# Attention phase: numerator, denominator and gating work re-divided among GpSimd, ScalarE and VectorE, with the key stage moved one trip earlier

A Trainium2 kernel in raw Bass, reviewed for correctness before it was run.

## The reference

~~~python
import numpy as np
import jax
import jax.numpy as jnp
def _softmax(x, axis=-1):
    return jax.nn.softmax(x, axis=axis)
def _gelu(x):
    return jax.nn.gelu(x, approximate=True)
def _silu(x):
    return jax.nn.silu(x)
def _sigmoid(x):
    return jax.nn.sigmoid(x)
def _layernorm(x, axis=-1, eps=1e-05):
    m = jnp.mean(x, axis=axis, keepdims=True)
    v = jnp.var(x, axis=axis, keepdims=True)
    return (x - m) / jnp.sqrt(v + eps)
def _scatter_add(tgt, idx, src, axis=0):
    return tgt.at[idx].add(src)
def _segment_sum(src, seg, n):
    return jax.ops.segment_sum(src, seg, n)
kernel_name = 'mk_macaron_d1_jaxref_r8_ae8249'
def setup_inputs(seed: int=0):
    np.random.seed(seed)
    _w = jnp.asarray
    def _L0_attn_setup():
        import jax, jax.numpy as jnp
        import numpy as np
        B, L, H, U = (4, 512, 128, 128)
        key = jax.random.key(seed)
        k0, k1, k2, k3 = jax.random.split(key, 4)
        inputs = jax.random.normal(k0, (B, L, H), dtype=jnp.float32)
        W_rkv = jax.random.normal(k1, (H, 3 * U), dtype=jnp.float32) / np.sqrt(H)
        b_rkv = jnp.zeros((3 * U,), dtype=jnp.float32)
        W_o = jax.random.normal(k2, (U, H), dtype=jnp.float32) / np.sqrt(U)
        b_o = jnp.zeros((H,), dtype=jnp.float32)
        r_min, r_max = (0.9, 0.999)
        u = jax.random.uniform(k3, (U,), dtype=jnp.float32)
        nu_log = jnp.log(-0.5 * jnp.log(u * (r_max ** 2 - r_min ** 2) + r_min ** 2))
        gamma_log = jnp.zeros((U,), dtype=jnp.float32)
        return {'inputs': inputs, 'W_rkv': W_rkv, 'b_rkv': b_rkv, 'W_o': W_o, 'b_o': b_o, 'nu_log': nu_log, 'gamma_log': gamma_log}
    _L0_attn_in = _L0_attn_setup()
    def _L0_ffn_setup():
        import jax, jax.numpy as jnp
        import numpy as np
        EPS = 1e-06
        N_EXPERTS = 8
        def _rms_norm(x, scale, eps=EPS):
            mean_sq = jnp.mean(x.astype(jnp.float32) ** 2, axis=-1, keepdims=True)
            s = scale.astype(jnp.float32) * jax.lax.rsqrt(mean_sq + eps)
            return x * s.astype(x.dtype)
        def _dist2(x, y):
            nx = jnp.sum(x ** 2, axis=-1)[..., :, None]
            ny = jnp.sum(y ** 2, axis=-1)[..., None, :]
            return nx + ny - 2.0 * (x @ y.T)
        key = jax.random.key(seed)
        ks = jax.random.split(key, 5)
        dim, hidden, E = (128, 256, N_EXPERTS)
        x = jax.random.normal(ks[0], (4, 256, dim), dtype=jnp.float32)
        scale = jnp.ones((dim,), dtype=jnp.float32)
        centroids = jax.random.normal(ks[1], (E, dim), dtype=jnp.float32)
        up_w = jax.random.normal(ks[2], (E, dim, hidden * 2), dtype=jnp.float32) * dim ** (-0.5)
        down_w = jax.random.normal(ks[3], (E, hidden, dim), dtype=jnp.float32) * hidden ** (-0.5)
        return {'x': x, 'scale': scale, 'centroids': centroids, 'up_w': up_w, 'down_w': down_w}
    _L0_ffn_in = _L0_ffn_setup()
    _d = {'L0_attn_inputs': _L0_attn_in['inputs'], 'L0_attn_W_rkv': _L0_attn_in['W_rkv'], 'L0_attn_b_rkv': _L0_attn_in['b_rkv'], 'L0_attn_W_o': _L0_attn_in['W_o'], 'L0_attn_b_o': _L0_attn_in['b_o'], 'L0_attn_nu_log': _L0_attn_in['nu_log'], 'L0_attn_gamma_log': _L0_attn_in['gamma_log'], 'L0_ffn_scale': _L0_ffn_in['scale'], 'L0_ffn_centroids': _L0_ffn_in['centroids'], 'L0_ffn_up_w': _L0_ffn_in['up_w'], 'L0_ffn_down_w': _L0_ffn_in['down_w']}
    _x0 = _d['L0_attn_inputs']
    _d['L0_attn_inputs'] = jax.random.normal(jax.random.fold_in(jax.random.key(seed), 1), (8, 512, 128), dtype=_x0.dtype)
    del _x0
    return _d
def reference(L0_attn_inputs, L0_attn_W_rkv, L0_attn_b_rkv, L0_attn_W_o, L0_attn_b_o, L0_attn_nu_log, L0_attn_gamma_log, L0_ffn_scale, L0_ffn_centroids, L0_ffn_up_w, L0_ffn_down_w):
    def _L0_attn_ref(inputs, W_rkv, b_rkv, W_o, b_o, nu_log, gamma_log):
        import jax, jax.numpy as jnp
        import numpy as np
        B, L, H, U = (4, 512, 128, 128)
        rkv = jnp.einsum('blh,hu->blu', inputs, W_rkv) + b_rkv
        r, k, v = jnp.split(rkv, 3, axis=-1)
        r = jax.nn.sigmoid(r)
        k = jnp.exp(k)
        kv = k * v
        u = jnp.concatenate([kv, k], axis=-1)
        nu = jnp.exp(jnp.concatenate([nu_log, nu_log]))
        gamma = jnp.exp(nu_log + gamma_log) - 1.0
        lam = jnp.exp(-nu)
        a = jnp.broadcast_to(lam, u.shape)
        def combine(c1, c2):
            a1, x1 = c1
            a2, x2 = c2
            return (a1 * a2, x1 * a2 + x2)
        _, y = jax.lax.associative_scan(combine, (a, u), axis=1)
        u1, u2 = jnp.split(y, 2, axis=-1)
        x = (u1 + gamma * kv) / (u2 + gamma * k + 1e-06) * r
        return jnp.einsum('blu,uh->blh', x, W_o) + b_o
    def _L0_ffn_ref(x, scale, centroids, up_w, down_w):
        import jax, jax.numpy as jnp
        import numpy as np
        EPS = 1e-06
        N_EXPERTS = 8
        def _rms_norm(x, scale, eps=EPS):
            mean_sq = jnp.mean(x.astype(jnp.float32) ** 2, axis=-1, keepdims=True)
            s = scale.astype(jnp.float32) * jax.lax.rsqrt(mean_sq + eps)
            return x * s.astype(x.dtype)
        def _dist2(x, y):
            nx = jnp.sum(x ** 2, axis=-1)[..., :, None]
            ny = jnp.sum(y ** 2, axis=-1)[..., None, :]
            return nx + ny - 2.0 * (x @ y.T)
        skip = x
        xn = _rms_norm(x, scale)
        ids = jnp.argmin(_dist2(xn, centroids), axis=-1)
        out = jnp.zeros_like(x)
        for e in range(N_EXPERTS):
            h = jnp.einsum('bsd,dh->bsh', xn, up_w[e])
            a, g = jnp.split(h, 2, axis=-1)
            y = jnp.einsum('bsh,hd->bsd', a * jax.nn.silu(g), down_w[e])
            out = jnp.where((ids == e)[..., None], y, out)
        return out + skip
    x = L0_attn_inputs
    x = x + 0.5 * _L0_ffn_ref(_layernorm(x, axis=-1), L0_ffn_scale, L0_ffn_centroids, L0_ffn_up_w, L0_ffn_down_w)
    x = x + _L0_attn_ref(_layernorm(x, axis=-1), L0_attn_W_rkv, L0_attn_b_rkv, L0_attn_W_o, L0_attn_b_o, L0_attn_nu_log, L0_attn_gamma_log)
    x = x + 0.5 * _L0_ffn_ref(_layernorm(x, axis=-1), L0_ffn_scale, L0_ffn_centroids, L0_ffn_up_w, L0_ffn_down_w)
    return x
_drawn_inputs = setup_inputs
def setup_inputs(seed=0):
    import zlib
    import numpy as np
    out = dict(_drawn_inputs(seed))
    spreads = {'L0_attn_b_rkv': (0.0, 0.1),
     'L0_attn_b_o': (0.0, 0.1),
     'L0_attn_gamma_log': (0.0, 2.0),
     'L0_ffn_scale': (1.0, 0.2)}
    factors = {}
    for name, (base, spread) in spreads.items():
        noise = np.random.default_rng([zlib.crc32(name.encode()), seed]).standard_normal(out[name].shape)
        drawn = base * np.exp(spread * noise) if base else spread * noise
        out[name] = jnp.asarray(drawn.astype(out[name].dtype))
    for name, factor in factors.items():
        out[name] = (out[name] * factor).astype(out[name].dtype)
    return out
~~~

## The kernel before

This version passed the check below.

Parts that the change does not touch are left out, as marked.

~~~python
import concourse.bass as bass
import numpy as np
from concourse import mybir
from contextlib import ExitStack
F32 = mybir.dt.float32
F32R = mybir.dt.float32r
BF16 = mybir.dt.bfloat16
I32 = mybir.dt.int32
ALU = mybir.AluOpType
ACT = mybir.ActivationFunctionType
AX = mybir.AxisListType
P = 128
B, L, D = 8, 512, 128
E, HID = 8, 256
TOKENS = B * L
TILES = TOKENS // P
BT = L // P
SLOT_TILES = TILES + E - 1
FFNS = 2
LN_EPS, RMS_EPS, DEN_EPS = 1e-5, 1e-6, 1e-6
ROUND = 1.5 * 2.0 ** 23
GATHER_BUFS = 7
DVE_SUMS = 2
XT_BUFS = 3
HT_BUFS = 4
Y_AHEAD = 2
DOWN_LAG = 4
HID_BUFS = 3
OUT_GROUP = 3
OUT_BUFS = 2 * OUT_GROUP
OUT_GROUPS = SLOT_TILES // OUT_GROUP
X_GROUPS = 4
X_TILES = TILES // X_GROUPS
DEPTH = 4
ROW_GROUPS = 2
ROW_TILES = TILES // ROW_GROUPS
ROW_BATCHES = B // ROW_GROUPS
UP_CHUNKS = 4
UP_CHUNK = E * 2 * HID // UP_CHUNKS
ROW_W = 144
ALPHA, BETA, TOKEN = D, D + 1, D + 2
GROUPS2 = ((0, 2), (2, 4), (4, 6), (6, 7), (7, 8))
LOAD_TILES = 3
LOADS = SLOT_TILES // LOAD_TILES
class Counter:
    def __init__(self, engine, sem):
        self.engine, self.sem, self.n = engine, sem, 0
    def mark(self, instruction):
        instruction.then_inc(self.sem, 1)
        self.n += 1
        return self.n
    def after(self, n):
        self.engine.wait_ge(self.sem, n)
def macaron(nc, x_in, w_rkv, b_rkv, w_o, b_o, nu_log, gamma_log, ffn_scale, centroids, up_w, down_w, out):
    xn_dram = nc.dram_tensor("xn_scratch", (TOKENS, D), F32, kind="Internal").ap()
    slot_dram = nc.dram_tensor("slot_scratch", (SLOT_TILES * P, ROW_W), F32, kind="Internal").ap()
    y_dram = nc.dram_tensor("y_scratch", (SLOT_TILES * P, D), F32, kind="Internal").ap()
    x_tiles = x_in.rearrange("b (t p) d -> p (b t) d", p=P)
    out_rows = out.rearrange("b l d -> (b l) d")
    xn_tiles = xn_dram.rearrange("(t p) d -> p t d", p=P)
    slot_tiles = slot_dram.rearrange("(t p) w -> p t w", p=P)
    y_tiles = y_dram.rearrange("(t p) d -> p t d", p=P)
    with ExitStack() as ctx:
        def sb(name, shape, dt=F32):
            return ctx.enter_context(nc.sbuf_tensor(name, shape, dt))
        def pb(name):
            return ctx.enter_context(nc.psum_tensor(name, [P, 512], F32))
        def sem(name):
            return ctx.enter_context(nc.semaphore(name))
# ... lines 70 to 103 left out
        lam = sb("lam", [P, 1])
        gamma = sb("gamma", [P, 1])
        neg_br = sb("neg_br", [P, 1])
        col_tmp = sb("col_tmp", [P, 2])
        lam_row = sb("lam_row", [P, L])
        ident = sb("ident", [P, P])
        ones_f = sb("ones_f", [P, TILES * E])
# ... lines 111 to 177 left out
        def slot_rows(f, j):
            return slot_rows2[:, j, 0:D] if f else gathered[:, j % GATHER_BUFS, :]
        def out_buf(j):
            full = TILES * ROW_W // D
            return out_rows2[:, j, :] if j < full else out_rest[:, j - full, :]
        xa = sb("xa", [P, 2, BT, D])
        xa_t = sb("xa_t", [D, 2, L])
        ex_r = sb("ex_r", [P, L])
        ex_r1 = up_raw[:, 0:2, :]
        ex_k = up_raw[:, 2:4, :]
        gk = up_raw[:, 4:6, :]
        kv = sb("kv", [P, L])
        u_kv = sb("u_kv", [P, 2, L])
        u_k = up_raw[:, 6:8, :]
        num = sb("num", [P, 2, L])
        den = sb("den", [P, L])
        den_r = sb("den_r", [P, 2, L])
        att_mem = down_raw[:, :, :, :].rearrange("p e c d -> p (e c d)").rearrange("p (i k l) -> p i k l", i=2, k=2)
        inv, gate_t = att_mem[:, 0, :, :], att_mem[:, 1, :, :]
        tr = [pb(f"tr{i}") for i in range(2)]
        up_ps = [pb(f"up_ps{i}") for i in range(2)]
# ... lines 199 to 201 left out
        score_ps = [[y_ps[0]] * 2 + [up_ps[0]] * 2 + [up_ps[1]] * 2 + [ht_ps[0], ht_ps[1]],
                    [y_ps[0]] * 4 + [up_ps[0]] * 2 + [up_ps[1], y_ps[1]]]
        rank2_ps = [(y_ps[0] if g < 2 else ht_ps[0])[:, TILES * E:2 * TILES * E] for g in range(len(GROUPS2))]
        count2_ps = [a[:, TILES * E // 2:TILES * E // 2 + E] for a in rank2_ps]
        r_ps, k_ps, v_ps, att_ps = up_ps[0], up_ps[1], (ht_ps[0], rank_ps), ht_ps[1]
# ... lines 207 to 271 left out
        rkv_done = sem("rkv_done")
        ex_k_ready = sem("ex_k_ready")
        rk_read = sem("rk_read")
        ex_ready = sem("ex_ready")
        kv_ready = sem("kv_ready")
        u_k_ready = sem("u_k_ready")
        u_kv_ready = sem("u_kv_ready")
        gkv_ready = sem("gkv_ready")
        num_ready = sem("num_ready")
        den_ready = sem("den_ready")
        inv_ready = sem("inv_ready")
        gate_ready = sem("gate_ready")
        att_done = sem("att_done")
        x1_ready = sem("x1_ready")
        x2_ready = sem("x2_ready")
        out_stored = sem("out_stored")
        def xn_written(engine, f, b):
            if f == 0:
                engine.wait_ge(xn_act_ready, b + 1)
                engine.wait_ge(xn_pool_ready, b + 1)
            else:
                engine.wait_ge(xn_act_ready, B + b + 1)
        def tile_here(engine, f, j):
            if f:
                engine.wait_ge(slots_loaded[j // LOAD_TILES], 16)
            else:
                engine.wait_ge(tile_gathered[j % GATHER_BUFS], 16 * (j // GATHER_BUFS + 1))
        block = ctx.enter_context(nc.Block())
# ... lines 300 to 333 left out
        def _(pool):
# ... lines 335 to 349 left out
            step.mark(pool.iota(iota_part[:, :], [[0, 1]], base=1, channel_multiplier=1, **low))
            step.mark(pool.iota(iota_tok_tile[:, :], [[P, TILES]], base=0, channel_multiplier=0, **low))
            step.mark(pool.iota(rank_code[:, :, :], [[-1, E], [0, TILES]], base=E, channel_multiplier=0, **low))
            step.mark(pool.iota(iota_j[:, :], [[0, 1]], base=0, channel_multiplier=1, **low))
            step.mark(pool.memset(tile_part[:, :], 1.0 / P))
            step.after(step.mark(pool.memset(empty_row[:, :], 0.0)))
            pool.memset(empty_row[:, TOKEN:TOKEN + 1].bitcast(I32), TOKENS).then_inc(rows_filled, 1)
            for b in range(B):
                g, i0 = b // ROW_BATCHES, BT * (b % ROW_BATCHES)
                pool.wait_ge(rows_ready, g + 1)
                r = first_rows[g]
                for i in range(2, BT):
                    last = pool.tensor_scalar(xn[:, BT * b + i, :], x[:, BT * b + i, :], r["val"][:, 1, i0 + i:i0 + i + 1],
                                              r["bias"][:, 1, i0 + i:i0 + i + 1], ALU.mult, ALU.add)
                last.then_inc(xn_pool_ready, 1)
            def gather_x(j):
                pool.indirect_dma_start(gathered[:, j % GATHER_BUFS, :], None, xn_dram,
                                        bass.IndirectOffsetOnAxis(ap=src_tok[:, j:j + 1], axis=0)
                                        ).then_inc(tile_gathered[j % GATHER_BUFS], 16)
            def scatter_rows(b):
                g = [b0 <= b < b1 for b0, b1 in GROUPS2].index(True)
                pool.wait_ge(pos2_ready, g + 1)
                xn_written(pool, 1, b)
                pool.wait_ge(ab_ready, 2 * (b + 1))
                for t in range(BT * b, BT * (b + 1)):
                    pool.indirect_dma_start(slot_dram, bass.IndirectOffsetOnAxis(ap=pos2[:, t:t + 1], axis=0),
                                            rows_out[:, t, :], None).then_inc(scattered, 16)
            def gather_y(t):
                pool.indirect_dma_start(xn[:, t, :], None, y_dram,
                                        bass.IndirectOffsetOnAxis(ap=pos_i[:, t:t + 1], axis=0)
                                        ).then_inc(y_gathered[t // BT], 16)
            def scatter_out(j):
                pool.wait_ge(y_ready, SLOT_TILES + j + 1)
                token = slot_rows2[:, j, TOKEN:TOKEN + 1].bitcast(I32)
                pool.indirect_dma_start(out_rows, bass.IndirectOffsetOnAxis(ap=token, axis=0),
                                        out_buf(j), None, bounds_check=TOKENS - 1,
                                        oob_is_err=False).then_inc(out_stored, 16)
            def denominator(b):
                pool.wait_ge(u_k_ready, b + 1)
                pool.wait_ge(ex_ready, b + 1)
                step.after(step.mark(pool.tensor_tensor(den[:, :], u_k[:, b % 2, :], gk[:, b % 2, :], ALU.add)))
                if b >= 2:
                    pool.wait_ge(inv_ready, b - 1)
                pool.tensor_tensor(den_r[:, b % 2, :], den[:, :], ex_r1[:, b % 2, :], ALU.mult).then_inc(den_ready, 1)
            def gated(b):
                if b < DVE_SUMS:
                    pool.wait_ge(num_ready, b + 1)
                else:
                    pool.wait_ge(gkv_ready, b - DVE_SUMS + 1)
                    pool.wait_ge(u_kv_ready, b + 1)
                    step.after(step.mark(pool.tensor_tensor(num[:, b % 2, :], num[:, b % 2, :], u_kv[:, b % 2, :], ALU.add)))
                pool.wait_ge(inv_ready, b + 1)
                if b >= 2:
                    pool.wait_ge(att_done, b - 1)
                pool.tensor_tensor(gate_t[:, b % 2, :], num[:, b % 2, :], inv[:, b % 2, :], ALU.mult).then_inc(gate_ready, 1)
            pool.wait_ge(route_ready, 1)
            pool.wait_ge(xn_stored, 16 * B)
            for j in range(SLOT_TILES):
                if j >= GATHER_BUFS:
                    pool.wait_ge(xt_transposed, j - GATHER_BUFS + 1)
                gather_x(j)
            pool.memset(rows_out[:, :, TOKEN + 1:ROW_W], 0.0).then_inc(tokens_filled, 1)
            pool.iota(rows_out[:, :, TOKEN:TOKEN + 1].bitcast(I32), [[P, TILES]], base=0, channel_multiplier=1).then_inc(tokens_filled, 1)
            for s in range(2):
                pool.wait_ge(y_stored[s], 16 * sum(1 for g in range(OUT_GROUPS) if g % 2 == s))
            for t in range(Y_AHEAD * BT):
                gather_y(t)
            for i in range(B + 2):
                if 2 <= i < B + 2:
                    denominator(i - 2)
                if i + Y_AHEAD < B:
                    for t in range(BT * (i + Y_AHEAD), BT * (i + Y_AHEAD + 1)):
                        gather_y(t)
                if 2 <= i < B + 2:
                    gated(i - 2)
                if i == B - 1:
                    pool.wait_ge(prefilled, 16)
                    pool.wait_ge(tokens_filled, 2)
                if i >= B - 1:
                    scatter_rows(i - B + 1)
            for b in range(3, B):
                scatter_rows(b)
            for j in range(SLOT_TILES):
                pool.wait_ge(slots_loaded[j // LOAD_TILES], 16)
                scatter_out(j)
        @block.scalar
        def _(act):
            step = Counter(act, act_step)
            act.preload_act_table_set("natural_log_exp_and_others")
            def columns():
                act.wait_ge(cols_loaded, 16 * 5)
                a = step.mark(nc.scalar.activation(col_tmp[:, 0:1], nu_c, ACT.Exp))
                nc.scalar.activation(col_tmp[:, 1:2], nu_c, ACT.Exp, bias=gam_c).then_inc(act_setup, 1)
                step.after(a)
                nc.scalar.activation(lam[:, :], col_tmp[:, 0:1], ACT.Exp, scale=-1.0).then_inc(act_setup, 1)
                nc.scalar.mul(neg_br[:, :], br_c, -1.0).then_inc(act_setup, 1)
            def transposed_copy(f, b):
                n = B * f + b
                act.wait_ge(xn_transposed, n + 1)
                if n >= 2:
                    act.wait_ge(scored, n - 1)
                nc.scalar.copy(xn_t[:, n % 2, :], (tr[1] if f else tr[n % 2])[:, :]).then_inc(xn_t_ready, 1)
            def base(t):
                b = t // BT
                xn_written(act, 0, b)
                last = nc.scalar.activation(x[:, t, :], x[:, t, :], ACT.Identity,
                                            bias=base_b[:, t:t + 1], scale=base_s[:, t:t + 1])
                if t % BT == BT - 1:
                    last.then_inc(base_ready, 1)
            def base_rows(j):
                act.wait_ge(slots_loaded[j // LOAD_TILES], 16)
                row = slot_rows2[:, j, :]
# ... lines 462 to 471 left out
            def experts(f):
# ... lines 473 to 493 left out
                for j in range(SLOT_TILES + 2):
# ... lines 495 to 498 left out
                    if j >= 2:
                        h_copy(j - 2)
                    if f == 0 and j < TILES:
                        base(j)
                    if f == 1 and j < SLOT_TILES:
                        base_rows(j)
            def normalise_first(b):
# ... lines 506 to 545 left out
            act.preload_act_table_set("natural_log_exp_and_others")
            def keys(b):
                act.wait_ge(rkv_done, 3 * b + 1)
                if b >= 2:
                    act.wait_ge(kv_ready, b - 1)
                    act.wait_ge(u_k_ready, b - 1)
                    act.wait_ge(den_ready, b - 1)
                nc.scalar.activation(ex_k[:, b % 2, :], k_ps[:, :], ACT.Exp, bias=bk_c).then_inc(ex_k_ready, 1)
                act.wait_ge(rkv_done, 3 * b + 3)
                if b >= 1:
                    act.wait_ge(ex_ready, b)
                nc.scalar.activation(ex_r[:, :], r_ps[:, :], ACT.Exp, bias=neg_br[:, :], scale=-1.0).then_inc(rk_read, 1)
            def keys_rest(b):
                act.wait_ge(ex_k_ready, b + 1)
                nc.scalar.activation(gk[:, b % 2, :], ex_k[:, b % 2, :], ACT.Identity, bias=den_eps[:, :], scale=gamma[:, :])
                act.wait_ge(rk_read, b + 1)
                nc.scalar.activation(ex_r1[:, b % 2, :], ex_r[:, :], ACT.Identity, bias=1.0).then_inc(ex_ready, 1)
            def normalise(i):
                if i < B:
                    r = rows[i % 2]
                    act.wait_ge(rows_ready, ROW_GROUPS + i + 1)
                    if i >= 2:
                        act.wait_ge(xa_transposed, i - 1)
                    for t in range(BT):
                        last = nc.scalar.activation(xa[:, i % 2, t, :], x[:, BT * i + t, :], ACT.Identity,
                                                    bias=r["bias"][:, 0, t:t + 1], scale=r["val"][:, 0, t:t + 1])
                    last.then_inc(xa_ready, 1)
            def gamma_kv(b):
                act.wait_ge(kv_ready, b + 1)
                if b >= 2:
                    act.wait_ge(gate_ready, b - 1)
                nc.scalar.activation(num[:, b % 2, :], kv[:, :], ACT.Copy, scale=gamma[:, :]).then_inc(gkv_ready, 1)
            def normalise_ffn(i):
                if DEPTH <= i < DEPTH + B:
                    r = rows[i % 2]
                    act.wait_ge(rows_ready, ROW_GROUPS + i + 1)
                    b = i - DEPTH
                    for t in range(BT):
                        last = nc.scalar.activation(rows_out[:, BT * b + t, 0:D], x[:, BT * b + t, :], ACT.Identity,
                                                    bias=r["bias"][:, 2, t:t + 1], scale=r["val"][:, 2, t:t + 1])
                    last.then_inc(xn_act_ready, 1)
            for i in range(B + DEPTH):
                seed(ROW_GROUPS + i, rows[i % 2])
                if i > 0:
                    normalise_ffn(i - 1)
                normalise(i)
                if DVE_SUMS + 2 <= i < B + 2:
                    gamma_kv(i - 2)
                if 1 <= i <= B:
                    keys(i - 1)
                if i < B:
                    act.wait_ge(xa_transposed, i + 1)
                    if i >= 2:
                        act.wait_ge(rkv_done, 3 * (i - 1))
                    nc.scalar.copy(xa_t[:, i % 2, :], tr[0][:, :]).then_inc(xa_t_ready, 1)
                if 1 <= i <= B:
                    keys_rest(i - 1)
                if 3 <= i < B + 3:
                    transposed_copy(1, i - 3)
            normalise_ffn(B + DEPTH - 1)
            act.preload_act_table_set("silu_and_others")
            experts(1)
        @block.vector
        def _(dve):
            step = Counter(dve, dve_step)
            v = nc.vector
            def row_moments(r, k, i, t):
                return v.bn_stats(r["stats"][:, k, i, :], x[:, t, :])
            def rows_1(r, after):
                s = r["stats"]
                if after is not None:
                    step.after(after)
                step.mark(v.tensor_tensor(r["mean"][:, :, :], s[:, :, :, 1], s[:, :, :, 4], ALU.add))
                step.mark(v.tensor_tensor(r["diff"][:, :, :], s[:, :, :, 1], s[:, :, :, 4], ALU.subtract))
                return step.mark(v.tensor_tensor(r["var"][:, :, :], s[:, :, :, 2], s[:, :, :, 5], ALU.add))
            def rows_2(r, after):
                step.after(after)
                step.mark(v.tensor_scalar(r["mean"][:, :, :], r["mean"][:, :, :], 0.5, None, ALU.mult))
                return step.mark(v.scalar_tensor_tensor(r["diff"][:, :, :], r["diff"][:, :, :], 0.25, r["diff"][:, :, :],
                                                        ALU.mult, ALU.mult))
            def rows_3(r, after):
                step.after(after)
                return step.mark(v.scalar_tensor_tensor(r["var"][:, :, :], r["var"][:, :, :], 1.0 / D, r["diff"][:, :, :],
                                                        ALU.mult, ALU.add))
            def rows_4(r, after):
                step.after(after)
                return step.mark(v.tensor_scalar(r["arg"][:, 0:r["kinds"], :], r["var"][:, :, :], LN_EPS, None, ALU.add))
            def rows_5(r, after):
                k = r["kinds"]
                step.after(after)
                v.scalar_tensor_tensor(r["arg"][:, k, :], r["arg"][:, k - 1, :], RMS_EPS, r["var"][:, k - 1, :],
                                       ALU.mult, ALU.add).then_inc(args_ready, 1)
            def rows_6(n, r):
                dve.wait_ge(seed_ready, n + 1)
# ... lines 640 to 648 left out
            def rows_9(r, t0, after):
                k, n = r["kinds"], r["n"]
                step.after(after)
                if k > 1:
                    step.mark(v.scalar_tensor_tensor(r["bias"][:, 0, :], r["mean"][:, 0, :], -1.0, r["val"][:, 0, :],
                                                     ALU.mult, ALU.mult))
                if k > 1 and t0 is not None:
                    step.mark(v.tensor_scalar(alpha_a[:, :], r["val"][:, 1, :], 0.5, 1.0, ALU.mult, ALU.add))
                    ab = step.mark(v.tensor_tensor(alpha_b[:, :], r["arg"][:, 2, :], r["val"][:, 2, :], ALU.mult))
                    v.tensor_copy(rows_out[:, t0:t0 + n, BETA:BETA + 1], r["mean"][:, 1, :].unsqueeze(2)).then_inc(ab_ready, 1)
                elif t0 is not None:
                    step.mark(v.tensor_scalar(base_s[:, t0:t0 + n], r["val"][:, k - 1, :], 0.5, 1.0, ALU.mult, ALU.add))
                    step.mark(v.scalar_tensor_tensor(base_b[:, t0:t0 + n], r["mean"][:, k - 1, :], -0.5,
                                                     r["val"][:, k - 1, :], ALU.mult, ALU.mult))
                v.scalar_tensor_tensor(r["bias"][:, k, :], r["mean"][:, k - 1, :], -1.0, r["val"][:, k, :],
                                       ALU.mult, ALU.mult).then_inc(rows_ready, 1)
                if k > 1 and t0 is not None:
                    step.after(ab)
                    v.tensor_tensor(rows_out[:, t0:t0 + n, ALPHA:ALPHA + 1], alpha_a[:, :].unsqueeze(2),
                                    alpha_b[:, :].unsqueeze(2), ALU.mult).then_inc(ab_ready, 1)
            by_token = "p e t -> p t e"
            def choose(f, b0, b1):
                t0, n = BT * b0, BT * (b1 - b0)
                here = (slice(None), slice(None), slice(t0, t0 + n))
                near = best[:, t0:t0 + n]
                wide = near.unsqueeze(1).to_broadcast([P, E, n])
                dve.wait_ge(scored, B * f + b1)
                near_ps = score_ps[f][b0][:, t0 * E:(t0 + n) * E].rearrange("p (t e) -> p t e", e=E)
                for b in range(b0, b1):
                    r, i0 = (rows[(b + DEPTH) % 2], 0) if f else (first_rows[b // ROW_BATCHES], BT * (b % ROW_BATCHES))
                    if f == 0 and b > b0:
                        continue
                    m = BT if f else n
                    part = slice(BT * (b - b0), BT * (b - b0) + m)
                    val = r["val"][:, r["kinds"], i0:i0 + m].unsqueeze(2).to_broadcast([P, m, E])
# ... lines 684 to 708 left out
            def place(g):
# ... lines 710 to 735 left out
                part = step.mark(v.scalar_tensor_tensor(over, over, float(P), wide(lead_step[:, g, :]), ALU.mult, ALU.mult))
                if not last:
                    step.mark(v.scalar_tensor_tensor(lead_sel[:, g, :], n_new[:, g, :], 0.0, lead_step[:, g, :], ALU.is_gt, ALU.mult))
                step.after(part)
                dve.wait_ge(ranks2_read, g + 1)
                part = step.mark(v.tensor_tensor(at, at, over, ALU.add))
                if not last:
                    step.mark(v.scalar_tensor_tensor(room[:, g + 1, :], n_tiles[:, g + 1, :], float(P), count[:, g + 1, :],
                                                     ALU.mult, ALU.subtract))
                step.after(part)
                part = step.mark(v.tensor_tensor(at, at, onehot[:, :, tokens], ALU.mult))
                if not last:
                    step.mark(v.tensor_tensor(lead_old[:, g + 1, :], lead_old[:, g, :], lead_sel[:, g, :], ALU.add))
                step.after(part)
                part = step.mark(v.tensor_reduce(pos[:, tokens], at.rearrange(by_token), axis=AX.X, op=ALU.add))
                step.after(part)
                v.tensor_copy(pos2[:, tokens], pos[:, tokens]).then_inc(pos2_ready, 1)
                if not last:
                    step.mark(v.scalar_tensor_tensor(offset[:, g + 1, :], lead_old[:, g + 1, :], float(P), count[:, g + 1, :],
                                                     ALU.mult, ALU.add))
            def experts_of_slots():
# ... lines 757 to 759 left out
                step.after(step.mark(v.tensor_reduce(exp2_f[:, :], started[:, :, :].rearrange("p g e -> p (g e)"), axis=AX.X, op=ALU.add)))
                v.tensor_scalar(exp2_i[:, :], exp2_f[:, :], float(E - 1), None, ALU.min).then_inc(experts_ready, 1)
            def up_low(c):
                dve.wait_ge(up_hi_ready, c + 1)
                at = slice(UP_CHUNK * c, UP_CHUNK * (c + 1))
                v.tensor_tensor(up_lo[:, at], up_flat[:, at], up_hi[:, at].bitcast(F32), ALU.subtract).then_inc(up_lo_ready, 1)
            def route(f):
# ... lines 767 to 811 left out
                step.after(step.mark(v.tensor_reduce(exp_f[:, :], past[:, :, :], axis=AX.X, op=ALU.add)))
                v.tensor_scalar(exp_i[:, :], exp_f[:, :], float(E - 1), None, ALU.min).then_inc(experts_ready, 1)
            def experts(f):
                def x_lo(j):
# ... lines 816 to 826 left out
                def y_copy(j):
# ... lines 828 to 833 left out
                    g = j // OUT_GROUP
                    if j % OUT_GROUP == 0 and g >= 2:
                        dve.wait_ge(y_stored[g % 2], 16 * (g // 2))
                    s = OUT_GROUP * (g % 2) + j % OUT_GROUP
# ... lines 838 to 859 left out
            def decay_row():
                dve.wait_ge(act_setup, 3)
                step.mark(v.tensor_scalar(gamma[:, :], col_tmp[:, 1:2], -1.0, None, ALU.add))
                step.mark(v.tensor_scalar(lam_row[:, 0:TILES * E], ones_f[:, :], lam[:, :], None, ALU.mult))
                step.mark(v.tensor_scalar(lam_row[:, TILES * E:L], ones_f[:, 0:L - TILES * E], lam[:, :], None, ALU.mult))
            def first_moments(g, i):
                t = ROW_TILES * g + i
# ... lines 867 to 908 left out
            for b0, b1 in ((0, 2), (2, 4), (4, 6), (6, 7), (7, 8)):
                choose(0, b0, b1)
                if b1 in (6, 7):
                    up_low(b1 - 6)
            route(0)
            experts(0)
            decay_row()
            first_room()
            dve.wait_ge(attw_loaded, 16 * (2 + BT))
            step.mark(v.tensor_copy(ones_r[:, :], ones_f[0:1, 0:P]))
            part = step.mark(v.tensor_copy(bo_hi[:, :], bo_row[:, :]))
            step.after(part)
            v.tensor_tensor(bo_lo[:, :], bo_row[:, :], bo_hi[:, :].bitcast(F32), ALU.subtract).then_inc(dve_setup, 1)
            xv = x[:, :, :].rearrange("p t d -> p (t d)")
            yv = xn[:, :, :].rearrange("p t d -> p (t d)")
            moments = Counter(dve, moments_ready)
            def attention_moments(b, tiles):
                if tiles[0] == 0:
                    rows_b = slice(L * b, L * (b + 1))
                    dve.wait_ge(y_gathered[b], 16 * BT)
                    dve.wait_ge(base_ready, b + 1)
                    v.tensor_tensor(xv[:, rows_b], xv[:, rows_b], yv[:, rows_b], ALU.add).then_inc(x1_ready, 1)
                    dve.wait_ge(x1_ready, b + 1)
                for t in tiles:
                    moments.mark(row_moments(rows[b % 2], 0, t, BT * b + t))
            for i in range(B + DEPTH):
                r = rows[i % 2]
                s = i - 2 if 2 <= i < B + 2 else None
                o = i - 3 if 3 <= i < B + 3 else None
                if i == 0:
                    attention_moments(0, range(BT))
                between = [t for t in range(BT)] if 3 <= i < B - 1 else []
                def next_moment():
                    if between:
                        attention_moments(i + 1, [between.pop(0)])
                if s is not None:
                    k = ex_k[:, s % 2, :]
                    dve.wait_ge(ex_k_ready, s + 1)
                    if s >= 2:
                        dve.wait_ge(den_ready, s - 1)
                    v.tensor_tensor_scan(u_k[:, s % 2, :], lam_row[:, :], k, 0.0, ALU.mult, ALU.add).then_inc(u_k_ready, 1)
                moments.after(moments.n)
                a = rows_1(r, None)
                if s is not None:
                    dve.wait_ge(rkv_done, 3 * s + 2)
                    if s > DVE_SUMS:
                        dve.wait_ge(gkv_ready, s - DVE_SUMS)
                    v.scalar_tensor_tensor(kv[:, :], v_ps[s % 2][:, :], bv_c, k, ALU.add, ALU.mult).then_inc(kv_ready, 1)
                a = rows_2(r, a)
                if s is not None:
                    dve.wait_ge(kv_ready, s + 1)
                    if s >= 2:
                        dve.wait_ge(gate_ready, s - 1)
                    v.tensor_tensor_scan(u_kv[:, s % 2, :], lam_row[:, :], kv[:, :], 0.0, ALU.mult, ALU.add).then_inc(u_kv_ready, 1)
                a = rows_3(r, a)
                next_moment()
                a = rows_4(r, a)
                next_moment()
                if s is not None and s < DVE_SUMS:
                    dve.wait_ge(u_kv_ready, s + 1)
                    if s >= 2:
                        dve.wait_ge(gate_ready, s - 1)
                    v.scalar_tensor_tensor(num[:, s % 2, :], kv[:, :], gamma[:, :], u_kv[:, s % 2, :],
                                           ALU.mult, ALU.add).then_inc(num_ready, 1)
                rows_5(r, a)
                if o is not None:
                    xb = xv[:, L * o:L * (o + 1)]
                    dve.wait_ge(att_done, o + 1)
                    dve.wait_ge(xa_ready, o + 1)
                    v.tensor_tensor(xb, xb, att_ps[:, :], ALU.add).then_inc(x2_ready, 1)
                a = rows_6(ROW_GROUPS + i, r)
                if o is not None:
                    nxt = rows[(i + 1) % 2]
                    dve.wait_ge(x2_ready, o + 1)
                    for t in range(BT):
                        moments.mark(row_moments(nxt, 1, t, BT * o + t))
                a = rows_7(r, a)
                next_moment()
                a = rows_8(r, a)
                next_moment()
                rows_9(r, BT * (i - DEPTH) if i >= DEPTH else None, a)
                if s is not None:
                    if s >= 2:
                        dve.wait_ge(gate_ready, s - 1)
                    dve.wait_ge(den_ready, s + 1)
                    v.reciprocal(inv[:, s % 2, :], den_r[:, s % 2, :]).then_inc(inv_ready, 1)
                if i < 3:
                    attention_moments(i + 1, range(BT))
                if i == 5:
                    choose(1, 0, 2)
                if i == 6:
                    place(0)
                if i == 7:
                    choose(1, 2, 4)
                if i == 8:
                    place(1)
                if i == 9:
                    choose(1, 4, 6)
                if i == 10:
                    place(2)
                    choose(1, 6, 7)
                if i == 11:
                    place(3)
                    choose(1, 7, 8)
                    place(4)
            experts_of_slots()
            experts(1)
        @block.tensor
        def _(pe):
            mm = nc.tensor.matmul
            pe.wait_ge(const_made, 6)
            pe.wait_ge(cent_loaded, 16 * 2)
            nc.tensor.transpose(rank_ps[:, 0:E], cent[:, :], ident[0:E, 0:E]).then_inc(pe_setup, 1)
            def warm_up(bank, n):
                for _ in range(n):
                    mm(bank[:, :], ones_b[:, :], iota_slot[:, 0:L // X_TILES, :], start=True, stop=True)
            def xn_transpose(f, b):
                n = B * f + b
                if f:
                    pe.wait_ge(x2_ready, b + 1)
                    pe.wait_ge(xn_t_ready, n)
                else:
                    pe.wait_ge(x_loaded[b], 16)
                    if n >= 2:
                        pe.wait_ge(xn_t_ready, n - 1)
                for t in range(BT):
                    last = nc.tensor.transpose((tr[1] if f else tr[n % 2])[:, t * P:(t + 1) * P], x[:, BT * b + t, :], ident[:, :])
                last.then_inc(xn_transposed, 1)
            def score_batch(f, b):
                n = B * f + b
                pe.wait_ge(xn_t_ready, n + 1)
                if f and score_ps[f][b] in (r_ps, k_ps):
                    pe.wait_ge(rk_read, B)
                if f and score_ps[f][b] is y_ps[1]:
                    pe.wait_ge(kv_ready, B)
                if f and b == 2:
                    pe.wait_ge(ranks2_read, 1)
                for t in range(BT):
# ... lines 1047 to 1062 left out
            def ranks2(g):
# ... lines 1064 to 1066 left out
                if g == 0:
                    pe.wait_ge(const_made, 15)
                else:
                    pe.wait_ge(ranks2_read, g)
                if g == 2:
# ... lines 1072 to 1080 left out
            def load_expert(f, j):
                return nc.values_load(exp2_i[j:j + 1, 0:1] if f else exp_i[0:1, j:j + 1], engines=(mybir.EngineType.PE,), min_val=0, max_val=E - 1,
                                      skip_runtime_bounds_check_because="a count of experts, cut at the last one")
            def experts(f):
# ... lines 1085 to 1169 left out
            def att_out(b):
# ... lines 1171 to 1173 left out
                mm(att_ps[:, :], ones_r[:, :], bo_lo[:, :], start=False, stop=False)
                pe.wait_ge(gate_ready, b + 1)
                for t in range(BT):
                    last = mm(att_ps[:, t * D:(t + 1) * D], gate_t[:, b % 2, t * P:(t + 1) * P], wo[:, :], start=False, stop=t == BT - 1)
                last.then_inc(att_done, 1)
            pe.wait_ge(attw_loaded, 16 * (2 + BT))
            pe.wait_ge(dve_setup, 3)
# ... lines 1181 to 1196 left out
_INS = ['L0_attn_inputs', 'L0_attn_W_rkv', 'L0_attn_b_rkv', 'L0_attn_W_o', 'L0_attn_b_o', 'L0_attn_nu_log',
        'L0_attn_gamma_log', 'L0_ffn_scale', 'L0_ffn_centroids', 'L0_ffn_up_w', 'L0_ffn_down_w']
def kernel(**inputs):
# ... lines 1200 to 1203 left out
    for name in _INS:
        a = np.ascontiguousarray(inputs[name])
        arrays[f"in_{name}"] = a
        args.append(nc.dram_tensor(f"in_{name}", a.shape, mybir.dt.from_np(a.dtype), kind="ExternalInput").ap())
    out = nc.dram_tensor("out", (B, L, D), F32, kind="ExternalOutput").ap()
# ... lines 1209 to 1212 left out
~~~

## The change

The change shortens the per-batch chain of the attention stage. ScalarE takes the exponentials of the previous batch at the head of each trip, VectorE scans `u_k` one trip earlier, and GpSimd forms the denominator a trip ahead of its use. The special path for the first `DVE_SUMS` batches goes away: every batch now uses ScalarE for gamma times kv, GpSimd for the sum in `numerator`, and VectorE for the reciprocal and the gate product.

~~~diff
--- before.py
+++ after.py
@@ -19,9 +19,8 @@
 FFNS = 2
 LN_EPS, RMS_EPS, DEN_EPS = 1e-5, 1e-6, 1e-6
 ROUND = 1.5 * 2.0 ** 23
 GATHER_BUFS = 7
-DVE_SUMS = 2
 XT_BUFS = 3
 HT_BUFS = 4
 Y_AHEAD = 2
 DOWN_LAG = 4
@@ -383,26 +382,18 @@
                 token = slot_rows2[:, j, TOKEN:TOKEN + 1].bitcast(I32)
                 pool.indirect_dma_start(out_rows, bass.IndirectOffsetOnAxis(ap=token, axis=0),
                                         out_buf(j), None, bounds_check=TOKENS - 1,
                                         oob_is_err=False).then_inc(out_stored, 16)
+            def numerator(b):
+                pool.wait_ge(gkv_ready, b + 1)
+                pool.wait_ge(u_kv_ready, b + 1)
+                pool.tensor_tensor(num[:, b % 2, :], num[:, b % 2, :], u_kv[:, b % 2, :], ALU.add).then_inc(num_ready, 1)
             def denominator(b):
-                pool.wait_ge(u_k_ready, b + 1)
                 pool.wait_ge(ex_ready, b + 1)
                 step.after(step.mark(pool.tensor_tensor(den[:, :], u_k[:, b % 2, :], gk[:, b % 2, :], ALU.add)))
                 if b >= 2:
                     pool.wait_ge(inv_ready, b - 1)
                 pool.tensor_tensor(den_r[:, b % 2, :], den[:, :], ex_r1[:, b % 2, :], ALU.mult).then_inc(den_ready, 1)
-            def gated(b):
-                if b < DVE_SUMS:
-                    pool.wait_ge(num_ready, b + 1)
-                else:
-                    pool.wait_ge(gkv_ready, b - DVE_SUMS + 1)
-                    pool.wait_ge(u_kv_ready, b + 1)
-                    step.after(step.mark(pool.tensor_tensor(num[:, b % 2, :], num[:, b % 2, :], u_kv[:, b % 2, :], ALU.add)))
-                pool.wait_ge(inv_ready, b + 1)
-                if b >= 2:
-                    pool.wait_ge(att_done, b - 1)
-                pool.tensor_tensor(gate_t[:, b % 2, :], num[:, b % 2, :], inv[:, b % 2, :], ALU.mult).then_inc(gate_ready, 1)
             pool.wait_ge(route_ready, 1)
             pool.wait_ge(xn_stored, 16 * B)
             for j in range(SLOT_TILES):
                 if j >= GATHER_BUFS:
@@ -414,15 +405,17 @@
                 pool.wait_ge(y_stored[s], 16 * sum(1 for g in range(OUT_GROUPS) if g % 2 == s))
             for t in range(Y_AHEAD * BT):
                 gather_y(t)
             for i in range(B + 2):
+                if 1 <= i <= B:
+                    pool.wait_ge(u_k_ready, i)
                 if 2 <= i < B + 2:
-                    denominator(i - 2)
+                    numerator(i - 2)
+                if 1 <= i <= B:
+                    denominator(i - 1)
                 if i + Y_AHEAD < B:
                     for t in range(BT * (i + Y_AHEAD), BT * (i + Y_AHEAD + 1)):
                         gather_y(t)
-                if 2 <= i < B + 2:
-                    gated(i - 2)
                 if i == B - 1:
                     pool.wait_ge(prefilled, 16)
                     pool.wait_ge(tokens_filled, 2)
                 if i >= B - 1:
@@ -584,23 +577,22 @@
                         last = nc.scalar.activation(rows_out[:, BT * b + t, 0:D], x[:, BT * b + t, :], ACT.Identity,
                                                     bias=r["bias"][:, 2, t:t + 1], scale=r["val"][:, 2, t:t + 1])
                     last.then_inc(xn_act_ready, 1)
             for i in range(B + DEPTH):
+                if 1 <= i <= B:
+                    keys(i - 1)
+                    keys_rest(i - 1)
+                if 2 <= i < B + 2:
+                    gamma_kv(i - 2)
                 seed(ROW_GROUPS + i, rows[i % 2])
                 if i > 0:
                     normalise_ffn(i - 1)
                 normalise(i)
-                if DVE_SUMS + 2 <= i < B + 2:
-                    gamma_kv(i - 2)
-                if 1 <= i <= B:
-                    keys(i - 1)
                 if i < B:
                     act.wait_ge(xa_transposed, i + 1)
                     if i >= 2:
                         act.wait_ge(rkv_done, 3 * (i - 1))
                     nc.scalar.copy(xa_t[:, i % 2, :], tr[0][:, :]).then_inc(xa_t_ready, 1)
-                if 1 <= i <= B:
-                    keys_rest(i - 1)
                 if 3 <= i < B + 3:
                     transposed_copy(1, i - 3)
             normalise_ffn(B + DEPTH - 1)
             act.preload_act_table_set("silu_and_others")
@@ -942,35 +934,23 @@
                     if between:
                         attention_moments(i + 1, [between.pop(0)])
                 if s is not None:
                     k = ex_k[:, s % 2, :]
-                    dve.wait_ge(ex_k_ready, s + 1)
-                    if s >= 2:
-                        dve.wait_ge(den_ready, s - 1)
-                    v.tensor_tensor_scan(u_k[:, s % 2, :], lam_row[:, :], k, 0.0, ALU.mult, ALU.add).then_inc(u_k_ready, 1)
                 moments.after(moments.n)
                 a = rows_1(r, None)
                 if s is not None:
                     dve.wait_ge(rkv_done, 3 * s + 2)
-                    if s > DVE_SUMS:
-                        dve.wait_ge(gkv_ready, s - DVE_SUMS)
+                    if s >= 1:
+                        dve.wait_ge(gkv_ready, s)
                     v.scalar_tensor_tensor(kv[:, :], v_ps[s % 2][:, :], bv_c, k, ALU.add, ALU.mult).then_inc(kv_ready, 1)
                 a = rows_2(r, a)
                 if s is not None:
                     dve.wait_ge(kv_ready, s + 1)
-                    if s >= 2:
-                        dve.wait_ge(gate_ready, s - 1)
                     v.tensor_tensor_scan(u_kv[:, s % 2, :], lam_row[:, :], kv[:, :], 0.0, ALU.mult, ALU.add).then_inc(u_kv_ready, 1)
                 a = rows_3(r, a)
                 next_moment()
                 a = rows_4(r, a)
                 next_moment()
-                if s is not None and s < DVE_SUMS:
-                    dve.wait_ge(u_kv_ready, s + 1)
-                    if s >= 2:
-                        dve.wait_ge(gate_ready, s - 1)
-                    v.scalar_tensor_tensor(num[:, s % 2, :], kv[:, :], gamma[:, :], u_kv[:, s % 2, :],
-                                           ALU.mult, ALU.add).then_inc(num_ready, 1)
                 rows_5(r, a)
                 if o is not None:
                     xb = xv[:, L * o:L * (o + 1)]
                     dve.wait_ge(att_done, o + 1)
@@ -986,15 +966,24 @@
                 next_moment()
                 a = rows_8(r, a)
                 next_moment()
                 rows_9(r, BT * (i - DEPTH) if i >= DEPTH else None, a)
+                if i < 3:
+                    attention_moments(i + 1, range(BT))
+                if 1 <= i <= B:
+                    u = i - 1
+                    dve.wait_ge(ex_k_ready, u + 1)
+                    if u >= 2:
+                        dve.wait_ge(den_ready, u - 1)
+                    v.tensor_tensor_scan(u_k[:, u % 2, :], lam_row[:, :], ex_k[:, u % 2, :], 0.0, ALU.mult, ALU.add).then_inc(u_k_ready, 1)
                 if s is not None:
-                    if s >= 2:
-                        dve.wait_ge(gate_ready, s - 1)
                     dve.wait_ge(den_ready, s + 1)
                     v.reciprocal(inv[:, s % 2, :], den_r[:, s % 2, :]).then_inc(inv_ready, 1)
-                if i < 3:
-                    attention_moments(i + 1, range(BT))
+                    dve.wait_ge(num_ready, s + 1)
+                    dve.wait_ge(inv_ready, s + 1)
+                    if s >= 2:
+                        dve.wait_ge(att_done, s - 1)
+                    v.tensor_tensor(gate_t[:, s % 2, :], num[:, s % 2, :], inv[:, s % 2, :], ALU.mult).then_inc(gate_ready, 1)
                 if i == 5:
                     choose(1, 0, 2)
                 if i == 6:
                     place(0)
~~~

## The check

The check is the build for the chip, then a run in the instruction-level simulator with its race detector on. The run must end, and the outputs must be finite and agree with the reference within bounds. The ways it can end:

A. it passes
B. a data race: two accesses to the same memory (SBUF, PSUM or DRAM) that nothing orders, a PSUM bank conflict among them
C. a semaphore race: a wait that different increments can meet, or an increment or clear that is not ordered with a wait and can change what the wait sees
D. deadlock or hang: instructions wait on each other for ever, whether the build finds the cycle, the simulator stops, or the run times out
E. NaN or inf turns up in an output or on the way
F. wrong values: finite, but they differ from the reference by more than the check allows
G. a read of memory that was never written or still holds another tile's data, or an access out of bounds
H. the build refuses the kernel: no space, an operand or instruction that the hardware rules do not allow, or a check of the builder such as low-precision accumulation
I. the chip stops the program with an error

## The review, before the run

**Counts**
- `num_ready` now rises once per batch, on GpSimd only. `gate_ready` rises on VectorE only, and `gkv_ready` starts at batch 0.
- The waits `gkv_ready >= s`, `gkv_ready >= b + 1` and `num_ready >= s + 1` match those counts, so no semaphore has two writers.

**Buffers that two engines share**
- `ex_k[b%2]`: `keys(b)` waits for `kv_ready` and `u_k_ready` at b-1. VectorE's `kv` read at s has already seen `ex_k_ready >= s+1`, in the previous trip's `u_k` block. Safe.
- `u_k`: the scan waits `den_ready >= u-1`, so the reader two batches back is done. Safe.
- `gk`, `ex_r1`: `keys(b)` waits `den_ready >= b-1`. Safe.
- `kv`: `gkv_ready >= s` covers ScalarE's read. The scan of s-1 is covered by the `step.after` waits in the later row stages.
- `u_kv[s%2]`: the `gate_ready` wait is gone, but the previous trip waited `num_ready >= s`. That covers `numerator(s-2)`.
- `num[b%2]`: `gamma_kv` waits `gate_ready >= b-1`, which follows the VectorE read. Safe.
- `den_r`: GpSimd waits `inv_ready >= b-1`. Safe.
- `gate_t`: VectorE waits `att_done >= s-1`. Safe.
- `inv`: VectorE both writes and reads it, with row-stage waits between uses. Safe.

**Deadlock**
- VectorE trip i issues `kv(i-2)`, `u_kv(i-2)`, the row stages and `u_k(i-1)`. Only then does it wait for `den_ready >= i-1` (GpSimd trip i-1) and `num_ready >= i-1` (GpSimd trip i).
- GpSimd trip i needs `u_k_ready >= i`, which is already issued, and `inv_ready >= i-2`, from VectorE trip i-1.
- `y_gathered[i+1]` comes from GpSimd trip i-1. Trips 8 and 9 close the same way.
- ScalarE now demands the projection of batch i-1 before `normalise(i)`. This holds if TensorE projects i-1 before it transposes `xa(i)`. The opposite order would hang, and that loop is not shown.

**Least trusted: `den`**
`den` has one buffer. `denominator(b-1)` ends with `tensor_tensor(den_r..., den, ex_r1...)`, which reads `den` and raises `den_ready` to b. The next write of `den` is the first operation of `denominator(b)`.

In the old version `gated(b-1)` stood between the two. It waited `inv_ready >= b`, and VectorE's reciprocal had waited `den_ready >= b`. That closed a chain from the read to the overwrite.

Now GpSimd trip b+1 passes these waits before writing `den`:
- `u_k_ready >= b+1`: that scan waited only `den_ready >= b-1`. VectorE's `den_ready >= b` wait comes after the scan.
- `gkv_ready >= b` and `ex_ready >= b+1`: ScalarE's `keys(b)` waited only `den_ready >= b-1`.
- `u_kv_ready >= b`: issued earlier in the same VectorE trip.

The operation between them, `numerator(b-1)`, raises `num_ready`, but GpSimd never waits on it. The `step.after` in `denominator(b)` comes after the write has been issued. For b of 6 and 7 there is not even a `y_gathered` wait on VectorE, so no semaphore chain remains.

The Trainium skill's "GPSIMD Engine Reference" says completion gates waiters on the semaphore and does not hold back the next Pool instruction. Each core does keep its own 16 partitions, so the values are probably right on silicon. A detector that wants a completion chain would still report read against overwrite.

The kernel treats this case as needing a wait elsewhere. `ex_r` is written and read by ScalarE alone, yet `keys` has `act.wait_ge(ex_ready, b)` before overwriting it. The doubt is whether the detector accepts program order for a same-engine overwrite after a read.

**Numerics and build**
The same formula is used for every batch. Shapes and dtypes are unchanged, all operands start at partition 0, and GpSimd touches no PSUM.

Chances: A 37, B 46, C 2, D 11, E 1, F 1, G 1, H 1, I 0.

Forecast: B

## The result

The version failed with a data race.

~~~text
RaceCondition: Single-core race (core 0)
WRITE(den) without proper synchronization with prior op READ(den) which is Pool instruction #93, but this WRITE is only synchronized with Pool instructions through #92.
Prior Instruction I-385 :  PL TensorTensor wait:S[const_made]>=17 out=[dt.float32@den_r_set:[[1024, 128], [1, 512]]] in=[dt.float32@den_set:[[512, 128], [1, 512]], dt.float32@up_raw_set:[[4096, 128], [1, 512]]] op=AluOpType.mult  update:S[den_ready]++1
Current Instruction I-403 :  PL TensorTensor wait:S[ex_ready]>=2 out=[dt.float32@den_set:[[512, 128], [1, 512]]] in=[dt.float32@up_raw_set+3584:[[4096, 128], [1, 512]], dt.float32@up_raw_set+2560:[[4096, 128], [1, 512]]] op=AluOpType.add  update:S[const_made]++1
~~~

## The repair

A later version passed the same check. Against the failing version:

~~~diff
--- before.py
+++ after.py
@@ -383,18 +383,20 @@
                 pool.indirect_dma_start(out_rows, bass.IndirectOffsetOnAxis(ap=token, axis=0),
                                         out_buf(j), None, bounds_check=TOKENS - 1,
                                         oob_is_err=False).then_inc(out_stored, 16)
             def numerator(b):
                 pool.wait_ge(gkv_ready, b + 1)
                 pool.wait_ge(u_kv_ready, b + 1)
                 pool.tensor_tensor(num[:, b % 2, :], num[:, b % 2, :], u_kv[:, b % 2, :], ALU.add).then_inc(num_ready, 1)
             def denominator(b):
                 pool.wait_ge(ex_ready, b + 1)
+                if b >= 1:
+                    pool.wait_ge(den_ready, b)
                 step.after(step.mark(pool.tensor_tensor(den[:, :], u_k[:, b % 2, :], gk[:, b % 2, :], ALU.add)))
                 if b >= 2:
                     pool.wait_ge(inv_ready, b - 1)
                 pool.tensor_tensor(den_r[:, b % 2, :], den[:, :], ex_r1[:, b % 2, :], ALU.mult).then_inc(den_ready, 1)
             pool.wait_ge(route_ready, 1)
             pool.wait_ge(xn_stored, 16 * B)
             for j in range(SLOT_TILES):
                 if j >= GATHER_BUFS:
                     pool.wait_ge(xt_transposed, j - GATHER_BUFS + 1)
~~~

## Why

**The fault.** `den` has one buffer, while `u_k`, `gk`, `num` and `den_r` have two. `denominator(b-1)` ends with `pool.tensor_tensor(den_r[:, b % 2, :], den[:, :], ex_r1[:, b % 2, :], ALU.mult).then_inc(den_ready, 1)`, which reads `den`. `denominator(b)` then overwrites `den` with its add. After the change nothing on GpSimd waits before that add, directly or through another engine, for the read to complete.

**Which trip the message shows.** The current instruction waits `S[ex_ready]>=2`, and `denominator(b)` waits `ex_ready >= b + 1`, so b is 1. Its inputs agree: offset 3584 is 7 × 512, the second half of `u_k`, and 2560 is 5 × 512, the second half of `gk`. The prior instruction uses the first halves of `den_r` and `ex_r1`, so it is the multiply of `denominator(0)`.

That multiply carries `S[const_made]>=17`, which fits the `step.after` on the add before it. So #92 is most likely that add. Waiting on the add proves nothing about the multiply, #93.

**Why no other wait closes it, for b = 1.**
- `u_k_ready >= 2`: VectorE issues the scan for u = 1 in trip 2, ahead of that trip's `dve.wait_ge(den_ready, s + 1)`. Trip 1 has no such wait, because `s` is None.
- `ex_ready >= 2`: `keys(1)` skips its `den_ready` wait, which needs b >= 2.
- `gkv_ready >= 1` and `u_kv_ready >= 1`: neither producer has waited on `den_ready` by then.
- `y_gathered[3]`: VectorE waits for it in trip 2 before that scan, and GpSimd issues those gathers after the multiply of `denominator(0)`. This gives issue order only, and the detector did not count it.

For larger b the `den_ready` waits reach only b-1, one short of the b that `denominator(b-1)` raises.

**What ordered it before.** For b = 1, the case in the message, two chains did.
- `gated(b-1)` ran on GpSimd before `denominator(b)` and waited `inv_ready >= b`. The reciprocal behind that count had waited `den_ready >= b`.
- VectorE scanned `u_k` for batch b in trip b+2, after the previous trip's `den_ready >= b` wait, and `denominator(b)` waited `u_k_ready >= b + 1`.

Moving the gate to VectorE cut the first chain. Moving the scan one trip earlier, ahead of that trip's `den_ready` wait, cut the second.

**The repair.** The line that does the work is `pool.wait_ge(den_ready, b)`; the guard `if b >= 1:` leaves out batch 0, which has no earlier multiply to wait for. Only the multiply increments `den_ready`, and it does so on completion, so a count of b means that the multiply of `denominator(b-1)` has finished reading `den`.

The wait stands before the add and covers every batch from 1 on. It cannot deadlock by itself, since the instruction it waits for is earlier in GpSimd's own stream. It is a real order of read before overwrite, not a way round the detector, and the repaired version passed.

**Not settled.** The message shown is one report, at b = 1, so nothing was seen of batches 2 to 7 in the failing run; that they had the same gap is read from the code. Whether moving only the gate, or only the denominator, would have passed was not run. The message reports missing order, not a wrong value.

## On a chip

Probably only the checker objects: the Trainium skill's page "GPSIMD Engine Reference" says that a core starts the next Pool instruction once it has finished its share of the last, and both accesses to `den` cover the same partitions, so each core overwrites only rows it has already read. This is an inference from that page and the code; the page's measured stale reads concern partitions written by a different core, and no chip run of this kernel is shown.

## The review in hindsight

The review named the buffer, the two instructions and the letter. The deciding step was to list each wait that GpSimd passes before the write and ask which `den_ready` count it carries: "that scan waited only `den_ready >= b-1`". It then took `keys`' `act.wait_ge(ex_ready, b)` on `ex_r` as a sign that this kernel orders a same-engine overwrite by semaphore.

There are two small flaws. "For b of 6 and 7 there is not even a `y_gathered` wait on VectorE, so no semaphore chain remains" treats that wait as possible cover for the other batches. The report came at b = 1, where VectorE does wait for `y_gathered[3]` before the scan. A gather issued after the multiply does not show that the multiply has completed.

The review also credited the old order to `gated(b-1)` alone. The old `u_k` scan, issued after the previous trip's `den_ready` wait, was a second chain, and the diff removes both.

## What to carry to other kernels

When work moves to another engine or a stage moves a trip earlier, list the waits that leave with it and ask which buffers they ordered besides the one they name. For a single-buffered scratch tile, find a wait before each overwrite that implies the last read's completion; neither program order on the same engine nor a DMA issued after the read satisfied this race detector. Where the reader already increments a semaphore, as the multiply does with `den_ready`, check whether the overwrite waits for the count that the last read raises; here that wait was the repair.
